# A change to a kernel

A Trainium2 kernel in raw Bass for eight cores. Each change is traced through the code before it is run; then its result is given, and at the end why.

## The inputs

From the reference program:

~~~python
kernel_name = 'mk_macaron_d1_jaxref_1024_81f2fd'
~~~

The reference program's inputs, by name, type and shape, before any split over the cores:

~~~text
L0_attn_hidden_states: float32 [8, 2048, 1024]
L0_attn_Wq: float32 [1024, 1024]
L0_attn_Wk: float32 [1024, 1024]
L0_attn_Wv: float32 [1024, 1024]
L0_attn_Wg1: float32 [128, 1024]
L0_attn_Wg2: float32 [1024, 128]
L0_attn_g_norm_weight: float32 [1024]
L0_attn_Wo: float32 [1024, 1024]
L0_ffn_q_w: float32 [1024, 1024]
L0_ffn_k_w: float32 [1024, 1024]
L0_ffn_v_w: float32 [64, 1024, 128]
L0_ffn_o_w: float32 [64, 128, 1024]
L0_ffn_sel_v_w: float32 [64, 1024]
L0_ffn_sel_o_w: float32 [64, 1024]
L0_ffn_route_scale: float32 [1]
~~~

## The kernel

This version passes the check below. Parts that the changes do not touch are left out, as marked.

~~~python
import contextlib
import numpy as np
import concourse.bass as bass
import concourse.mybir as mybir
from concourse.bass_utils import run_bass_kernel_spmd
F32 = mybir.dt.float32
BF16 = mybir.dt.bfloat16
AF = mybir.ActivationFunctionType
ALU = mybir.AluOpType
AX = mybir.AxisListType
T = 2048
D = 1024
H = 8
E = 8
NT = 16
ND = 8
NCH = 16
EPS_LN = 1e-5
EPS_GLA = 1e-5
SCALE_FFN = float(1.0 / np.sqrt(128.0))
SCALE_GLA = float(128.0 ** -0.5)
NEG_BIG = -1.0e30
class Signal:
    def __init__(self, handle, step):
        self.handle = handle
        self.step = step
        self.n = 0
    def on(self, instruction):
        instruction.then_inc(self.handle, self.step)
        self.n += 1
        return self.n
class Engine:
    def __init__(self, engine):
        self.e = engine
        self.past = {}
    def wait_ge(self, signal, count):
        if count > self.past.get(id(signal), 0):
            self.past[id(signal)] = count
            self.e.wait_ge(signal.handle, count * signal.step)
    def wait_bank(self, freed, bank):
        if bank in freed:
            self.wait_ge(*freed[bank])
COMPUTE_SIGNALS = (
    "cast",
    "ln_var", "ln_veps", "ln_lg", "ln_rstd", "ln_half", "ln_nmr", "ln_xst", "ln_tp", "ln_xn",
    "sel_ps", "sel_ev", "sig", "g_m1", "g_eq1", "g_mk", "g_m2", "g_f", "g_ge", "g_gp",
    "vgate", "ogate",
# ... lines 48 to 55 left out
DMA_SIGNALS = ("ident_in", "const_in", "stg0", "stg1", "gsc0", "gsc1", "gbc", "y_out")
class Pieces:
    def __init__(self):
        self.all = []
        self.groups = {}
    def add(self, name, pieces):
        first = len(self.all)
        for source, dest in pieces:
            self.all.append((source, dest))
        self.groups[name] = (first, len(self.all))
    def last(self, name):
        return self.groups[name][1]
def head_slices(din_t, dst, dst0, h):
    out = []
    for g in range(2):
        v = din_t.ap().rearrange("p (c j) -> p c j", c=ND)
        out.append((v[:, g * 4:(g + 1) * 4, h * 128:(h + 1) * 128],
                    dst[:, dst0 + g * 512:dst0 + (g + 1) * 512].rearrange("p (c j) -> p c j", c=4)))
    return out
def columns(din_t, col0, ncols, dst, dst0):
    return [(din_t.ap()[:, col0 + i * 512:col0 + (i + 1) * 512],
             dst[:, dst0 + i * 512:dst0 + (i + 1) * 512]) for i in range(ncols // 512)]
NSL = H * 4
SPLIT = NSL - 4
def prologue_groups(g):
    return [("sel", g), ("k", 0, g), ("q", 0, g)]
def lead_groups():
    return [("v", 0, i, eg) for i in range(2) for eg in range(2)]
# ... lines 84 to 123 left out
def final_groups():
    for j in range(5, 8):
        yield ("o", NSL - 2, j)
    yield ("den", NSL - 1)
    yield ("ctx", NSL - 1)
    for j in range(8):
        yield ("o", NSL - 1, j)
def bank_numbers():
    banks = {}
    for group in ([g for k in range(4) for g in prologue_groups(k)] + lead_groups()
                  + [g for n in range(NSL) for _, g in slot_groups(n)]
                  + list(final_groups())):
        if group[0] not in ("ctx", "gate"):
            banks[group] = len(banks) % 4
    return banks
NU = 16
def build_program():
    nc = bass.Bass("TRN2", target_bir_lowering=False)
    din = {}
    def inp(name, shape, dtype=F32):
        din[name] = nc.dram_tensor(name, list(shape), dtype, kind="ExternalInput")
    inp("x", [128, NT * D])
    inp("wq_t", [128, ND * D]); inp("wk_t", [128, ND * D]); inp("wv_t", [128, ND * D])
    inp("wg1_t", [128, ND * 128]); inp("wg2_t", [128, D]); inp("wo_t", [128, ND * D])
    inp("gnw", [128, ND])
    inp("fq_t", [128, ND * D]); inp("fk_t", [128, ND * D])
    inp("fv", [128, ND * H * D]); inp("fo", [128, H * E * D])
    inp("fsel_t", [128, ND * 128]); inp("route", [128, 1])
    inp("ident", [128, 128], BF16); inp("triu", [128, 128], BF16)
    inp("onesb", [128, 128], BF16); inp("onesf", [128, 128], F32)
    gsc = nc.dram_tensor("gsc", [2 * 4 * 64, 512], BF16)
    y = nc.dram_tensor("y", [128, NT * D], F32, kind="ExternalOutput")
    stk = contextlib.ExitStack()
    def sb(name, part, free, dt):
        return stk.enter_context(nc.sbuf_tensor(name, [part, free], dt))
    def psr(name, part, free, dt):
        return stk.enter_context(nc.psum_tensor(name, [part, free], dt))
    with stk:
        X = sb("X", 128, NT * D, F32)
        XN = sb("XN", 128, ND * T, BF16)
        ARN = sb("ARN", 128, 16384, BF16)
        WA = sb("WA", 128, 8192, BF16)
        WB = sb("WB", 128, 8192, BF16)
        QKW = sb("QKW", 128, 2048, BF16)
        STG = sb("STG", 128, 1024, F32)
        QH = sb("QH", 128, T, BF16)
        KH = sb("KH", 128, T, BF16)
        VH = sb("VH", 128, T, BF16)
        U1 = sb("U1", 128, T, F32)
        EXPT = sb("EXPT", 128, 1024, BF16)
        CTXH = sb("CTXH", 128, 1024, BF16)
        GTM = sb("GTM", 128, NT * 64, F32)
        GOTM = sb("GOTM", 128, NT * 64, BF16)
        GFMH = sb("GFMH", 128, 1024, BF16)
        SCR = sb("SCR", 128, 512, F32)
        SC2 = sb("SC2", 128, 512, F32)
        LNS = sb("LNS", 128, 64, F32)
        IDT = sb("IDT", 128, 128, BF16)
        TRIU = sb("TRIU", 128, 128, BF16)
        ONESB = sb("ONESB", 128, 128, BF16)
        ONESF = sb("ONESF", 128, 128, F32)
        VACC = sb("VACC", 128, 256, F32)
        CTXN = sb("CTXN", 128, 512, BF16)
        ROUTE = sb("ROUTE", 128, 1, F32)
        GNW = sb("GNW", 128, ND, F32)
        PSP = psr("psp", 128, 2048, F32)
        PSB = [PSP[:, i * 512:(i + 1) * 512] for i in range(4)] + [
            psr("psb4", 128, 512, F32)[:, :], psr("psb5", 128, 512, F32)[:, :]]
        PBB = [psr(f"pbb{i}", 128, 1024, BF16) for i in range(2)]
        G1 = KH
        class S:
            pass
        S.x_in = [Signal(stk.enter_context(nc.semaphore(f"x_in{i}")), 16) for i in range(NT)]
        (S.cast, S.ln_var, S.ln_veps, S.ln_lg, S.ln_rstd, S.ln_half, S.ln_nmr, S.ln_xst, S.ln_tp,
         S.ln_xn,
         S.sel_ps, S.sel_ev, S.sig, S.g_m1, S.g_eq1, S.g_mk, S.g_m2, S.g_f, S.g_ge, S.g_gp,
         S.vgate, S.ogate,
         S.gt_ps, S.gt_ev, S.qk_ps, S.qk_ev, S.qk0_ev, S.v_ps, S.vacc, S.vh, S.s_ps, S.es, S.ctx_ps,
         S.den, S.odd, S.dn_ps, S.lden, S.rden, S.cs, S.gctx, S.o_ps, S.o_ev,
         S.g1_ps, S.g1_ev, S.kp_ps, S.qp_ps, S.vp_ps, S.gp_ps, S.pq_ev, S.vev,
         S.ke, S.kcp, S.ksc, S.kcy, S.klz, S.kiz, S.qm,
         S.sc_ps, S.ptm, S.kt_ps, S.ktt, S.oc_ps, S.st_ps, S.spb, S.gb, S.og, S.gnws,
         S.sqb, S.sq_ps, S.ssq, S.iv, S.ivl, S.inv,
         S.wo_ps, S.wo_add) = (
            Signal(stk.enter_context(nc.semaphore(n)), 1) for n in COMPUTE_SIGNALS)
        S.ident_in, S.const_in, S.stg0, S.stg1, S.gsc0, S.gsc1, S.gbc, S.y_out = (
            Signal(stk.enter_context(nc.semaphore(n)), 16) for n in DMA_SIGNALS)
        S.stg = (S.stg0, S.stg1)
        S.gsc = (S.gsc0, S.gsc1)
        def gla_weights(idx):
            hp, kind = idx // 3, idx % 3
            slot = (idx % 4) * 2048
# ... lines 216 to 222 left out
        def big_buffer(f, item):
            return (WA[:, :], WB[:, :], ARN[:, 8192:16384])[(item + f) % 3]
        def value_weights(f, h):
            return big_buffer(f, 2 * h - 2 if h else -1)
        def output_weights(f, h):
            return ARN[:, 8192:16384] if (f, h) == (0, 7) else big_buffer(f, 2 * h + 1)
        def value_pieces(f, h):
            return [p for dc in range(ND)
                    for p in columns(din["fv"], dc * H * D + h * 1024, 1024, value_weights(f, h), dc * 1024)]
        def output_pieces(f, h):
            return columns(din["fo"], h * 8192, 8192, output_weights(f, h), 0)
        def head_pieces(h):
            return head_slices(din["fq_t"], QKW, 0, h) + head_slices(din["fk_t"], QKW, 1024, h)
        def slot_loads(f, n):
# ... lines 237 to 248 left out
            elif q4 < 3:
                if h + 2 < H:
                    out.append((("fv0", "fv1")[q4 - 1], f, h + 2))
                elif f == 0 and h + 1 == H:
                    out += [("gw", 2 * q4 - 2), ("gw", 2 * q4 - 1)]
            elif h + 1 < H:
# ... lines 255 to 258 left out
        FSEL = GFMH
# ... lines 260 to 270 left out
                contents["fo1", f, h] = output_pieces(f, h)[8:]
        for idx in range(12):
            contents["gw", idx] = gla_weights(idx)
        early = ((("fsel", 0), ("qk", 0, 0), ("fv0", 0, 0), ("fv1", 0, 0)),
                 (("fv0", 1, 0), ("fv1", 1, 0), ("qk", 1, 0), ("fsel", 1)))
        P = Pieces()
        for f in range(2):
            for name in early[f]:
                P.add(name, contents[name])
            for n in range(NSL):
                for name in slot_loads(f, n):
                    P.add(name, contents[name])
            if f == 0:
                P.add("wo1", contents["wo1"])
                for idx in range(4, 12):
                    P.add(("gw", idx), contents["gw", idx])
        BANK = bank_numbers()
        def FH(f, h):
            return f * H + h
        def FHQ(f, h, q4):
            return (f * H + h) * 4 + q4
        def GW(hp, kind):
            return ((hp * 3 + kind) % 4) * 2048
        def QS(u, z):
            return QH[:, (u % 2) * 1024 + z * 512:(u % 2) * 1024 + (z + 1) * 512]
        def EK(u, z):
            return (EXPT, CTXH)[u % 2][:, z * 512:(z + 1) * 512]
        def VS(u, i):
            return VH[:, (u % 2) * 1024 + i * 256:(u % 2) * 1024 + (i + 1) * 256]
        def KF(z):
            return U1[:, z * 512:(z + 1) * 512]
        def ZF(z):
            return U1[:, 1024 + z * 512:1024 + (z + 1) * 512]
        def CARRY(z):
            return LNS[:, z:z + 1]
        GNWS = LNS[:, 8:16]
        SSQ = LNS[:, 16:32]
        INV = LNS[:, 32:48]
        GB = (SCR, SC2)
        GTB = GTM[:, :].bitcast(BF16)
        def PTM(z):
            return GTB[:, z * 512:(z + 1) * 512]
        KTT = GTB[:, 1024:2048]
        def SQ(z):
            return GOTM[:, z * 512:(z + 1) * 512]
        def SPB(c):
            return GFMH[:, (c % 2) * 256:(c % 2 + 1) * 256]
        BA = PSB[0:2]
        BSC = PSB[2:4]
        BO = PSB[4:6]
        BKT = PBB[0]
        BST = PBB[1][:, :].bitcast(F32)
        def ES(r):
            return (EXPT[:, 0:512], EXPT[:, 512:1024], CTXH[:, 0:512], CTXH[:, 512:1024])[r % 4]
        UB = U1[:, :].bitcast(BF16)
        LNT = (VH[:, 0:1024], VH[:, 1024:2048], EXPT, CTXH)
        GSCR = ARN[:, 0:4096].bitcast(F32)
        GCTX = ARN[:, 0:4096]
        GBC = ARN[:, 4096:8192]
        RDEN = GOTM[:, :].bitcast(F32)
        DEN = (SCR, SC2)
        BS = PSB[4:6]
        BCTX = (PBB[0][:, :].bitcast(F32), PBB[1][:, :].bitcast(F32))
        def KHB(h):
            return KH[:, :] if h % 2 == 0 else UB[:, 2048:4096]
        def VHB(h):
            return VH[:, :] if h % 2 == 0 else UB[:, 0:2048]
        def QK0(f, wi, g):
            return f * 8 + 2 * g + 1 - wi
        def QKN(f, h, wi, g):
            return (f * (H - 1) + h - 1) * 8 + (1 - wi) * 4 + g
        def SL(f, n):
            return f * NSL + n
        def UZ(u, z):
            return u * 2 + z
        def den_count(f, n, t2):
            done = f * (SPLIT * 15 + (NSL - SPLIT) * 7)
            if n < SPLIT:
                return done + n * 15 + t2
            return done + SPLIT * 15 + (n - SPLIT) * 7 + t2 // 2
        def odd_count(f, n, t2):
            return (f * (NSL - SPLIT) + n - SPLIT) * 8 + (t2 - 1) // 2
        def ODD(n):
            return KH[:, (n % 2) * 1024:(n % 2 + 1) * 1024].bitcast(F32)
        def wait_summed(engine, f, n, t2):
            if n < 0:
                engine.wait_ge(S.den, den_count(f - 1, NSL, 0))
            elif n < SPLIT or t2 % 2 == 0:
                engine.wait_ge(S.den, den_count(f, n, max(1 + n // SPLIT, t2)))
            else:
                engine.wait_ge(S.odd, odd_count(f, n, max(3, t2)))
        def sp_program(e):
            sp = Engine(e)
            def load_x(i):
                S.x_in[i].on(sp.e.dma_start(X[:, i * D:(i + 1) * D], din["x"].ap()[:, i * D:(i + 1) * D]))
# ... lines 366 to 373 left out
        def pool_program(e):
            gp = Engine(e)
            def cast_piece(p):
                gp.wait_ge(S.stg[p % 2], p // 2 + 1)
                S.cast.on(gp.e.tensor_copy(P.all[p][1], STG[:, (p % 2) * 512:(p % 2 + 1) * 512]))
            def cast(name):
                for p in range(*P.groups[name]):
                    cast_piece(p)
            def wait_free(name):
                kind = name[0] if isinstance(name, tuple) else name
                if kind == "fv0":
# ... lines 385 to 389 left out
                    else:
                        gp.wait_ge(S.o_ps, FHQ(name[1], h - 1, 3) * 8 + 8)
                elif kind == "fo0" and name[2] == 0:
                    gp.wait_ge(S.wo_ps, 32 * name[1])
                elif kind == "fo0":
# ... lines 395 to 418 left out
            for f in range(2):
                if f == 1:
                    gp.wait_ge(S.vp_ps, NU * 2)
                    cast(("fv0", 1, 0))
                    cast(("fv1", 1, 0))
                    gp.wait_ge(S.gp_ps, NU * 2)
                    cast(("qk", 1, 0))
                    gp.wait_ge(S.oc_ps, NU * 2)
                    gp.wait_ge(S.spb, NU * 4)
                    cast(("fsel", 1))
                else:
# ... lines 430 to 449 left out
        def pe_program(e):
            pe = Engine(e)
            freed = {}
            def mm(out, lhsT, rhs, start, stop):
                return pe.e.matmul(out, lhsT, rhs, start=start, stop=stop, skip_group_check=True)
            def norm_tile(ln, i):
                pe.wait_ge(S.ident_in, 1)
                pe.wait_ge(S.ln_xst, ln * NT + i + 1)
                pe.wait_bank(freed, ("t", i % 2))
                for dc in range(ND):
                    last = pe.e.transpose(PBB[i % 2][:, dc * 128:(dc + 1) * 128],
                                          LNT[i % 4][:, dc * 128:(dc + 1) * 128],
                                          IDT[:, :])
                S.ln_tp.on(last)
                freed[("t", i % 2)] = (S.ln_xn, ln * NT + i + 1)
            def select_gates(f, g):
                b = BANK["sel", g]
# ... lines 467 to 518 left out
            def output_group(f, n, j):
                b = BANK["o", n, j]
                tl, dh = j // 2, j % 2
                w = output_weights(f, n // 4)
                pe.wait_ge(S.gctx, SL(f, n) * 4 + tl + 1)
                pe.wait_ge(S.cast, P.last(("fo1", f, n // 4)))
                pe.wait_bank(freed, b)
                for x in range(E):
                    last = mm(PSB[b], GCTX[:, x * 512 + tl * 128:x * 512 + (tl + 1) * 128],
                              w[:, x * 1024 + dh * 512:x * 1024 + (dh + 1) * 512], x == 0, x == E - 1)
                S.o_ps.on(last)
                freed[b] = (S.o_ev, SL(f, n) * 8 + j + 1)
            def group(f, g):
                if g[0] == "sel":
                    select_gates(f, g[1])
                elif g[0] in ("q", "k"):
                    head_group(f, "qk".index(g[0]), g[1], g[2])
                elif g[0] == "v":
                    expert_group(f, g[1], g[2], g[3])
                elif g[0] == "gt":
                    gate_transposes(f, g[1])
                elif g[0] == "den":
                    denominators(f, g[1])
                elif g[0] == "o":
                    output_group(f, g[1], g[2])
            def scores(f, r):
                n, t2 = r // NT, r % NT
                h, q4 = n // 4, n % 4
                if h == 0:
                    pe.wait_ge(S.qk0_ev, QK0(f, 1, t2 // 4) + 1)
                    pe.wait_ge(S.qk0_ev, QK0(f, 0, q4) + 1)
                else:
                    pe.wait_ge(S.qk_ev, QKN(f, h, 1, t2 // 4) + 1)
                    pe.wait_ge(S.qk_ev, QKN(f, h, 0, q4) + 1)
                pe.wait_bank(freed, 4 + r % 2)
                S.s_ps.on(mm(BS[r % 2], KHB(h)[:, t2 * 128:(t2 + 1) * 128],
                             QH[:, q4 * 512:(q4 + 1) * 512], True, True))
                freed[4 + r % 2] = (S.es, f * NSL * NT + r + 1)
            def context(f, r):
                n, t2 = r // NT, r % NT
                h = n // 4
                pe.wait_ge(S.es, f * NSL * NT + r + 1)
                pe.wait_ge(S.vh, FH(f, h) * NT + t2 + 1)
                if t2 == 0:
                    pe.wait_bank(freed, ("t", n % 2))
                last = mm(BCTX[n % 2], VHB(h)[:, t2 * 128:(t2 + 1) * 128], ES(r), t2 == 0, t2 == NT - 1)
                if t2 == NT - 1:
                    S.ctx_ps.on(last)
                    freed[("t", n % 2)] = (S.cs, SL(f, n) + 1)
            def ffn(f):
                for i in range(NT):
                    norm_tile(2 * f, i)
                    if i >= 4 and i % 4 < 3:
                        group(f, prologue_groups(i // 4 - 1)[i % 4])
                for g in prologue_groups(3) + lead_groups():
                    group(f, g)
                scores(f, 0)
                scores(f, 1)
                for n in range(NSL):
                    placed = slot_groups(n)
                    for t2 in range(NT):
                        r = n * NT + t2
                        if r + 2 < NSL * NT:
                            scores(f, r + 2)
                        for at, g in placed:
                            if at == t2:
                                group(f, g)
                        context(f, r)
                for g in final_groups():
                    group(f, g)
            def key_group(u, z):
                hp, q4 = u // 4, u % 4
                pe.wait_ge(S.cast, P.last(("gw", hp * 3)))
                pe.wait_bank(freed, z)
                w0 = GW(hp, 0) + z * 1024
                for dc in range(ND):
                    last = mm(BA[z], WA[:, w0 + dc * 128:w0 + (dc + 1) * 128],
                              XN[:, dc * T + q4 * 512:dc * T + (q4 + 1) * 512], dc == 0, dc == ND - 1)
                S.kp_ps.on(last)
                freed[z] = (S.ke, UZ(u, z) + 1)
            def query_group(u, z):
                hp, q4 = u // 4, u % 4
                pe.wait_ge(S.cast, P.last(("gw", hp * 3 + 1)))
                pe.wait_bank(freed, z)
                w0 = GW(hp, 1) + z * 1024
                for dc in range(ND):
                    last = mm(BA[z], WA[:, w0 + dc * 128:w0 + (dc + 1) * 128],
                              XN[:, dc * T + q4 * 512:dc * T + (q4 + 1) * 512], dc == 0, dc == ND - 1)
                S.qp_ps.on(last)
                freed[z] = (S.pq_ev, UZ(u, z) + 1)
            def value_group(u, g):
                hp, q4 = u // 4, u % 4
                pe.wait_ge(S.cast, P.last(("gw", hp * 3 + 2)))
                pe.wait_bank(freed, 2 + g)
                w0 = GW(hp, 2)
                for tl in range(2):
                    t0 = q4 * 512 + (2 * g + tl) * 128
                    for dc in range(ND):
                        last = mm(BSC[g][:, tl * 256:(tl + 1) * 256], XN[:, dc * T + t0:dc * T + t0 + 128],
                                  WA[:, w0 + dc * 256:w0 + (dc + 1) * 256], dc == 0, dc == ND - 1)
                S.vp_ps.on(last)
                freed[2 + g] = (S.vev, UZ(u, g) + 1)
# ... lines 621 to 646 left out
            def chunk(u, j):
                first = u % 4 == 0 and j == 0
                c = slice(j * 128, (j + 1) * 128)
                for z in range(2):
# ... lines 651 to 655 left out
                    last = mm(BO[z][:, c], VS(u, j)[:, zc], PTM(z)[:, c], True, first)
                    if not first:
                        pe.wait_ge(S.spb, u * 4 + j)
                        last = mm(BO[z][:, c], SPB(u * 4 + j - 1)[:, zc], QS(u, z)[:, c], False, True)
                    if j == 3:
                        S.oc_ps.on(last)
                        freed[4 + z] = (S.sqb, UZ(u, z) + 1)
                pe.wait_ge(S.ktt, u + 1)
                if first:
                    pe.wait_bank(freed, ("t", 1))
                for z in range(2):
                    zc = slice(z * 128, (z + 1) * 128)
                    last = mm(BST[:, zc], KTT[:, (z * 4 + j) * 128:(z * 4 + j + 1) * 128],
                              VS(u, j)[:, zc], first and z == 0, True)
                S.st_ps.on(last)
                freed[("t", 1)] = (S.spb, u * 4 + j + 1)
            def squares(u):
                pe.wait_bank(freed, 2)
                for j in range(4):
                    for z in range(2):
                        pe.wait_ge(S.sqb, UZ(u, z) + 1)
                        last = mm(BSC[0][:, j:j + 1], SQ(z)[:, j * 128:(j + 1) * 128], ONESB[:, 0:1],
                                  j == 0 and z == 0, True)
                S.sq_ps.on(last)
                freed[2] = (S.ssq, u + 1)
            def output_job(i, dh):
                n = i * 2 + dh
                pe.wait_ge(S.og, UZ(12 + i // 4, 1) + 1)
                pe.wait_ge(S.cast, P.last("wo1"))
                pe.wait_bank(freed, n % 4)
                for hh in range(H):
                    last = mm(PSB[n % 4], ARN[:, hh * T + i * 128:hh * T + (i + 1) * 128],
                              WB[:, hh * 1024 + dh * 512:hh * 1024 + (dh + 1) * 512], hh == 0, hh == H - 1)
                S.wo_ps.on(last)
                freed[n % 4] = (S.wo_add, n + 1)
            def gla():
                pe.wait_ge(S.cast, P.last("wg1"))
                for i in range(6):
                    norm_tile(1, i)
                for g in range(4):
                    for i in range(4 * g + 6, min(4 * g + 10, NT)):
                        norm_tile(1, i)
                    pe.wait_ge(S.ln_xn, NT + 4 * g + 4)
                    pe.wait_bank(freed, g % 2)
                    for dc in range(ND):
                        last = mm(BA[g % 2], QKW[:, dc * 128:(dc + 1) * 128],
                                  XN[:, dc * T + g * 512:dc * T + (g + 1) * 512], dc == 0, dc == ND - 1)
                    S.g1_ps.on(last)
                    freed[g % 2] = (S.g1_ev, g + 1)
                for z in range(2):
                    key_group(0, z)
                for z in range(2):
                    query_group(0, z)
                for g in range(2):
                    value_group(0, g)
                for u in range(NU):
                    more = u + 1 < NU
                    for z in range(2):
                        gate_group(u, z)
                    chunk_scores(u)
                    if more:
                        key_group(u + 1, 0)
                    chunk(u, 0)
                    if more:
                        key_group(u + 1, 1)
                    chunk(u, 1)
                    if u > 0:
                        squares(u - 1)
                    if more:
                        query_group(u + 1, 0)
                    chunk(u, 2)
                    if more:
                        query_group(u + 1, 1)
                    chunk(u, 3)
                    if more:
                        for g in range(2):
                            value_group(u + 1, g)
                for i in range(NT):
                    if i == 4:
                        squares(NU - 1)
                    for dh in range(2):
                        output_job(i, dh)
            ffn(0)
            gla()
            ffn(1)
        def act_program(e):
            act = Engine(e)
            def normalize_tile(ln, i):
                act.wait_ge(S.ln_nmr, ln * 4 + i // 4 + 1)
                act.wait_ge(S.ln_tp, ln * NT + (i - 3 if i > 3 else 0))
                S.ln_xst.on(act.e.activation(LNT[i % 4][:, :], X[:, i * D:(i + 1) * D],
                                             AF.Identity, bias=LNS[:, 32 + i:33 + i],
                                             scale=LNS[:, 48 + i:49 + i]))
            def deviation(ln, g):
                i0 = 4 * g
                rstd = LNS[:, 48 + i0:52 + i0]
                act.wait_ge(S.ln_veps, ln * 4 + g + 1)
                S.ln_lg.on(act.e.activation(rstd, rstd, AF.Ln))
                act.wait_ge(S.ln_lg, ln * 4 + g + 1)
                S.ln_rstd.on(act.e.activation(rstd, rstd, AF.Exp, scale=-0.5))
                act.wait_ge(S.ln_rstd, ln * 4 + g + 1)
            def evict_group(f, g):
                act.wait_ge(S.sel_ps, f * 4 + g + 1)
                S.sel_ev.on(act.e.copy(
                    U1[:, :].rearrange("p (s x) -> p s x", s=2)[:, :, g * 256:(g + 1) * 256].rearrange(
                        "p s (t c) -> p t s c", t=4),
                    PSB[BANK["sel", g]].rearrange("p (t s c) -> p t s c", t=4, s=2)))
                for wi in (1, 0):
                    act.wait_ge(S.qk_ps, f * H * 8 + 2 * g + 2 - wi)
                    S.qk0_ev.on(act.e.copy((QH, KH)[wi][:, g * 512:(g + 1) * 512],
                                           PSB[BANK["qk"[wi], 0, g]]))
            def sigmoid(f, k):
                act.wait_ge(S.sel_ev, f * 4 + 2 * k + 2)
                logits = U1[:, :].rearrange("p (s x) -> p s x", s=2)[:, :, k * 512:(k + 1) * 512]
                S.sig.on(act.e.activation(logits, logits, AF.Sigmoid))
            def reciprocal_denominators(f, n):
                act.wait_ge(S.dn_ps, SL(f, n) + 1)
                act.wait_ge(S.cs, SL(f, n))
                S.lden.on(act.e.activation(RDEN, PSB[BANK["den", n]], AF.Ln))
                act.wait_ge(S.lden, SL(f, n) + 1)
                S.rden.on(act.e.activation(RDEN, RDEN, AF.Exp, scale=-1.0))
            def store_gates(f, g):
                act.wait_ge(S.gt_ev, f * 4 + g + 1)
                row = (f * 4 + g) * 64
                S.gsc[g % 2].on(act.e.dma_start(gsc.ap()[row:row + 64, :],
                                                GFMH[0:64, (g % 2) * 512:(g % 2 + 1) * 512]))
            def spread_gates(f, n):
                h, q4 = n // 4, n % 4
                act.wait_ge(S.gsc[q4 % 2], f * 2 + q4 // 2 + 1)
                act.wait_ge(S.gctx, SL(f, n) * 4)
                row = (f * 4 + q4) * 64 + h * 8
                run = gsc.ap()[row:row + 8, :].rearrange("x t -> (x t)")
                S.gbc.on(act.e.dma_start(GBC, run.partition_broadcast(128)))
            def ffn(f):
                for g in range(4):
                    deviation(2 * f, g)
                    normalize_tile(2 * f, 4 * g)
                    normalize_tile(2 * f, 4 * g + 1)
                    if g > 1:
                        evict_group(f, g - 2)
                    normalize_tile(2 * f, 4 * g + 2)
                    normalize_tile(2 * f, 4 * g + 3)
                sigmoid(f, 0)
                evict_group(f, 2)
                evict_group(f, 3)
                sigmoid(f, 1)
                for n in range(NSL):
                    for t2 in range(NT):
                        r = SL(f, n) * NT + t2
                        act.wait_ge(S.s_ps, r + 1)
                        if t2 >= 4:
                            wait_summed(act, f, n, t2 - 4)
                        else:
                            wait_summed(act, f, n - 1, t2 + 12)
                        S.es.on(act.e.activation(ES(r), BS[r % 2], AF.Exp, scale=SCALE_FFN))
                        if t2 == 4 and n > 0:
                            reciprocal_denominators(f, n - 1)
                        if n == 0 and t2 in (11, 12):
                            store_gates(f, t2 - 11)
                        if n == 1 and t2 in (1, 2):
                            store_gates(f, t2 + 1)
                        if t2 == (8 if n else 13):
                            spread_gates(f, n)
                reciprocal_denominators(f, NSL - 1)
            def front(u):
                for z in range(2):
                    act.wait_ge(S.kp_ps, UZ(u, z) + 1)
                    act.wait_ge(S.kcp, UZ(u - 1, z) + 1)
                    act.wait_ge(S.ksc, UZ(u - 1, z) + 1)
                    S.ke.on(act.e.activation(KF(z), BA[z], AF.Exp))
                for z in range(2):
                    act.wait_ge(S.kcy, UZ(u, z) + 1)
                    S.klz.on(act.e.activation(ZF(z), ZF(z), AF.Ln))
                for z in range(2):
                    act.wait_ge(S.klz, UZ(u, z) + 1)
                    S.kiz.on(act.e.activation(ZF(z), ZF(z), AF.Exp, scale=-1.0))
            def inverse(q4):
                act.wait_ge(S.iv, q4 + 1)
                S.ivl.on(act.e.activation(INV[:, q4 * 4:(q4 + 1) * 4], INV[:, q4 * 4:(q4 + 1) * 4], AF.Ln))
                act.wait_ge(S.ivl, q4 + 1)
                S.inv.on(act.e.activation(INV[:, q4 * 4:(q4 + 1) * 4], INV[:, q4 * 4:(q4 + 1) * 4],
                                          AF.Exp, scale=-0.5))
            def queries(u):
                for z in range(2):
                    act.wait_ge(S.qp_ps, UZ(u, z) + 1)
                    S.pq_ev.on(act.e.activation(QS(u, z), BA[z], AF.Silu))
            def gla():
                for g in range(4):
                    deviation(1, g)
                    for i in range(4 * g, 4 * g + 4):
                        normalize_tile(1, i)
                front(0)
                queries(0)
                for u in range(NU):
                    for z in range(2):
                        act.wait_ge(S.gp_ps, UZ(u, z) + 1)
                        act.wait_ge(S.og, UZ(u - 1, z) + 1)
                        S.gb.on(act.e.activation(GB[z][:, 0:512], BA[z], AF.Silu))
                    if u + 1 < NU:
                        front(u + 1)
                    if u >= 13:
                        inverse(u - 13)
                    if u + 1 < NU:
                        queries(u + 1)
                    for z in range(2):
                        act.wait_ge(S.oc_ps, UZ(u, z) + 1)
                        act.wait_ge(S.og, UZ(u, z) + 1)
                        act.wait_ge(S.sq_ps, u)
                        S.sqb.on(act.e.activation(SQ(z), BO[z], AF.Square, scale=SCALE_GLA))
                inverse(3)
            S.ident_in.on(act.e.dma_start(IDT[:, :], din["ident"].ap()))
            for i in (0, 2, 4, 5, 6, 7, 8, 10, 12, 14):
                S.x_in[i].on(act.e.dma_start(X[:, i * D:(i + 1) * D], din["x"].ap()[:, i * D:(i + 1) * D]))
            for nm, dst in (("triu", TRIU), ("onesb", ONESB), ("onesf", ONESF),
                            ("route", ROUTE), ("gnw", GNW)):
                S.const_in.on(act.e.dma_start(dst[:, :], din[nm].ap()))
            ffn(0)
            gla()
            ffn(1)
            for i in range(NT):
                q4, tl = i // 4, i % 4
                act.wait_ge(S.o_ev, FHQ(1, H - 1, q4) * 8 + tl * 2 + 2)
                S.y_out.on(act.e.dma_start(y.ap()[:, i * D:(i + 1) * D], X[:, i * D:(i + 1) * D]))
            act.wait_ge(S.y_out, NT)
        def dve_program(e):
            dve = Engine(e)
            v = dve.e
            def statistics(ln, i):
                if ln == 0:
                    dve.wait_ge(S.x_in[i], 1)
                elif ln == 1:
                    dve.wait_ge(S.o_ev, FHQ(0, H - 1, i // 4) * 8 + (i % 4) * 2 + 2)
                else:
                    dve.wait_ge(S.wo_add, 2 * i + 2)
                st = SCR[:, (i % 2) * 12:(i % 2) * 12 + 12]
                dve.wait_ge(S.ln_var, ln * NT + i - 1)
                v.bn_stats(st[:, 0:6], X[:, i * D:i * D + 512])
                n = S.ln_half.on(v.bn_stats(st[:, 6:12], X[:, i * D + 512:(i + 1) * D]))
                dve.wait_ge(S.ln_half, n)
                S.ln_var.on(v.bn_aggr(LNS[:, 2 * i:2 * i + 2], st))
            def variance(ln, g):
                i0 = 4 * g
                mv = LNS[:, 2 * i0:2 * i0 + 8].rearrange("p (i k) -> p i k", k=2)
                rstd = LNS[:, 48 + i0:52 + i0].rearrange("p (i k) -> p i k", k=1)
                dve.wait_ge(S.ln_var, ln * NT + i0 + 4)
                S.ln_veps.on(v.tensor_scalar(rstd, mv[:, :, 1:2], EPS_LN, None, ALU.add))
            def shift(ln, g):
                i0 = 4 * g
                mv = LNS[:, 2 * i0:2 * i0 + 8].rearrange("p (i k) -> p i k", k=2)
                nmr = LNS[:, 32 + i0:36 + i0].rearrange("p (i k) -> p i k", k=1)
                rstd = LNS[:, 48 + i0:52 + i0].rearrange("p (i k) -> p i k", k=1)
                dve.wait_ge(S.ln_rstd, ln * 4 + g + 1)
                S.ln_nmr.on(v.scalar_tensor_tensor(nmr, mv[:, :, 0:1], -1.0, rstd, ALU.mult, ALU.mult))
            def place_tile(ln, i):
                dve.wait_ge(S.ln_tp, ln * NT + i + 1)
                dst = XN.ap().rearrange("p (c t) -> p c t", c=ND)[:, :, i * 128:(i + 1) * 128]
                S.ln_xn.on(v.tensor_copy(dst, PBB[i % 2].ap().rearrange("p (c q) -> p c q", c=ND)))
            def layernorm(ln):
                for i in range(4):
                    statistics(ln, i)
                variance(ln, 0)
                shift(ln, 0)
                for g in range(4):
                    for k in range(4):
                        if g < 3:
                            statistics(ln, 4 * g + 4 + k)
                        place_tile(ln, 4 * g + k)
                    if g < 3:
                        variance(ln, g + 1)
                        shift(ln, g + 1)
            def gates(f, half, k):
                done, to = ((S.vgate, GTM), (S.ogate, GOTM))[half]
                dve.wait_ge(S.sig, f * 2 + k + 1)
                if f == 0 and half == 0 and k == 0:
                    dve.wait_ge(S.const_in, 5)
                p, mk, ge = (b[:, :].rearrange("p (g e) -> p g e", e=8) for b in (
                    U1[:, half * 1024 + k * 512:half * 1024 + (k + 1) * 512], GSCR[:, 0:512], GSCR[:, 512:1024]))
                m1, m2, w = (SC2[:, j * 64:(j + 1) * 64] for j in range(3))
                m13, m23, w3 = (m.rearrange("p (g o) -> p g o", o=1) for m in (m1, m2, w))
                dve.wait_ge(S.g_m1, S.g_m1.on(v.reduce_max(m13, p, AX.X)))
                dve.wait_ge(S.g_eq1, S.g_eq1.on(
                    v.tensor_tensor(mk, p, m13.to_broadcast([128, 64, 8]), ALU.is_equal)))
                dve.wait_ge(S.g_mk, S.g_mk.on(
                    v.scalar_tensor_tensor(mk, mk, NEG_BIG, p, ALU.mult, ALU.add)))
                dve.wait_ge(S.g_m2, S.g_m2.on(v.reduce_max(m23, mk, AX.X)))
                dve.wait_ge(S.g_f, S.g_f.on(v.tensor_tensor(w, m1, m2, ALU.add)))
                dve.wait_ge(S.g_ge, S.g_ge.on(
                    v.tensor_tensor(ge, p, m23.to_broadcast([128, 64, 8]), ALU.is_ge)))
                dve.wait_ge(S.g_f, S.g_f.on(v.tensor_scalar(w, w, 1e-9, None, ALU.max)))
                n = S.g_gp.on(v.tensor_tensor(ge, ge, p, ALU.mult))
                dve.wait_ge(S.g_f, S.g_f.on(v.reciprocal(w, w)))
                dve.wait_ge(S.g_f, S.g_f.on(
                    v.tensor_tensor(w, w, ROUTE[:, 0:1].to_broadcast([128, 64]), ALU.mult)))
                dve.wait_ge(S.g_gp, n)
                done.on(v.tensor_tensor(to[:, k * 512:(k + 1) * 512].rearrange("p (g e) -> p g e", e=8), ge,
                                        w3.to_broadcast([128, 64, 8]), ALU.mult))
            def evict_gates(f, g):
                dve.wait_ge(S.gt_ps, f * 4 + g + 1)
                dve.wait_ge(S.gsc[g % 2], f * 2 + g // 2)
                S.gt_ev.on(v.tensor_copy(GFMH[0:64, (g % 2) * 512:(g % 2 + 1) * 512],
                                         PSB[BANK["gt", g]].bitcast(BF16)[0:64, 0:512]))
            def evict_head(f, wi, h, g):
                dve.wait_ge(S.qk_ps, FH(f, h) * 8 + (1 - wi) * 4 + g + 1)
                dst = QH[:, :] if wi == 0 else KHB(h)
                if wi == 0:
                    dve.wait_ge(S.s_ps, (SL(f, (h - 1) * 4 + g) + 1) * NT)
                S.qk_ev.on(v.tensor_copy(dst[:, g * 512:(g + 1) * 512], PSB[BANK["qk"[wi], h, g]]))
            def value_tile(f, h, i):
                n = (FH(f, h) * NT + i) * 8
                vacc = (VACC[:, 0:128], VACC[:, 128:256])
                dve.wait_ge(S.vh, FH(f, h) * NT + i)
                dve.wait_ge(S.vgate, f * 2 + i // 8 + 1)
# ... lines 968 to 989 left out
            def gate_context(tl):
                c = slice(tl * 128, (tl + 1) * 128)
                S.gctx.on(v.tensor_tensor(
                    GCTX.rearrange("p (x t) -> p x t", x=E)[:, :, c],
                    CTXN[:, c].rearrange("p (o t) -> p o t", o=1).to_broadcast([128, E, 128]),
                    GBC.rearrange("p (x t) -> p x t", x=E)[:, :, c], ALU.mult))
# ... lines 996 to 1004 left out
            def join_sums(f, n):
                dve.wait_ge(S.den, den_count(f, n, 14))
                dve.wait_ge(S.odd, odd_count(f, n, 15))
                S.odd.on(v.tensor_tensor(ODD(n), ODD(n), DEN[n % 2][:, 0:512], ALU.add))
            def out_add(f, n, j):
                ti, dh = (n % 4) * 4 + j // 2, j % 2
                dve.wait_ge(S.o_ps, SL(f, n) * 8 + j + 1)
                x = X[:, ti * D + dh * 512:ti * D + (dh + 1) * 512]
                S.o_ev.on(v.scalar_tensor_tensor(x, PSB[BANK["o", n, j]], 0.5, x, ALU.mult, ALU.add))
            def group(f, g):
                if g[0] == "gate":
                    gates(f, g[1], g[2])
                elif g[0] in ("q", "k"):
                    evict_head(f, "qk".index(g[0]), g[1], g[2])
                elif g[0] == "v" and g[3] == 1:
                    value_tile(f, g[1], g[2])
                elif g[0] == "gt":
                    evict_gates(f, g[1])
                elif g[0] == "ctx":
                    gated_context(f, g[1])
                    if g[1] < SPLIT:
                        for tl in range(4):
                            gate_context(tl)
                elif g[0] == "o":
                    out_add(f, g[1], g[2])
            def ffn(f):
                layernorm(2 * f)
                gates(f, 0, 0)
                for g in lead_groups():
                    group(f, g)
                for n in range(SPLIT):
                    for _, g in slot_groups(n):
                        group(f, g)
                for n in range(SPLIT, NSL):
                    placed = slot_groups(n)
                    for t2 in range(NT):
                        for at, g in placed:
                            if at == t2:
                                group(f, g)
                        if t2 % 2 and t2 > 1:
                            add_odd(f, n, t2)
                        if n > SPLIT and 4 <= t2 < 8:
                            gate_context(t2 - 4)
                    join_sums(f, n)
                for g in final_groups():
                    group(f, g)
                    if g[0] == "ctx":
                        for tl in range(4):
                            gate_context(tl)
# ... lines 1054 to 1057 left out
                    dve.wait_ge(S.kcy, UZ(u - 1, z) + 1)
                S.ksc.on(v.tensor_tensor_scan(ZF(z), ONESF[:, 0:1].to_broadcast([128, 512]), KF(z),
                                              CARRY(z) if u % 4 else 0.0, ALU.mult, ALU.add))
                S.kcp.on(v.tensor_copy(EK(u, z), KF(z)))
                dve.wait_ge(S.ksc, UZ(u, z) + 1)
                S.kcy.on(v.tensor_copy(CARRY(z), ZF(z)[:, 511:512]))
            def normalize_query(u, z):
                dve.wait_ge(S.kiz, UZ(u, z) + 1)
                dve.wait_ge(S.pq_ev, UZ(u, z) + 1)
                S.qm.on(v.tensor_tensor(QS(u, z), QS(u, z), ZF(z), ALU.mult))
            def evict_values(u, g):
                dve.wait_ge(S.vp_ps, UZ(u, g) + 1)
                S.vev.on(v.tensor_copy(VH[:, (u % 2) * 1024 + g * 512:(u % 2) * 1024 + (g + 1) * 512], BSC[g]))
            def state_copy(u, j):
                dve.wait_ge(S.st_ps, u * 4 + j + 1)
                S.spb.on(v.tensor_copy(SPB(u * 4 + j), BST[:, 0:256]))
            def sum_squares(u):
                hp, q4 = u // 4, u % 4
                ssq = SSQ[:, q4 * 4:(q4 + 1) * 4]
                dve.wait_ge(S.sq_ps, u + 1)
                if hp == 0:
                    S.ssq.on(v.tensor_copy(ssq, BSC[0][:, 0:4]))
                else:
                    dve.wait_ge(S.ssq, u - 3)
                    S.ssq.on(v.tensor_tensor(ssq, ssq, BSC[0][:, 0:4], ALU.add))
                if hp == 3:
                    dve.wait_ge(S.ssq, u + 1)
                    S.iv.on(v.tensor_scalar(INV[:, q4 * 4:(q4 + 1) * 4], ssq, 1.0 / D, EPS_GLA,
                                            ALU.mult, ALU.add))
            def output_add(i, dh):
                n = i * 2 + dh
                dve.wait_ge(S.wo_ps, n + 1)
                dve.wait_ge(S.inv, i // 4 + 1)
                x = X[:, i * D + dh * 512:i * D + (dh + 1) * 512]
                S.wo_add.on(v.scalar_tensor_tensor(x, PSB[n % 4], INV[:, i:i + 1], x, ALU.mult, ALU.add))
            def gla():
                layernorm(1)
                dve.wait_ge(S.ln_xn, 2 * NT)
                S.gnws.on(v.tensor_scalar(GNWS, GNW[:, :], SCALE_GLA, None, ALU.mult))
                for g in range(4):
                    dve.wait_ge(S.g1_ps, g + 1)
                    S.g1_ev.on(v.tensor_copy(G1[:, g * 512:(g + 1) * 512], BA[g % 2]))
                for z in range(2):
                    scan(0, z)
                for z in range(2):
                    normalize_query(0, z)
                for g in range(2):
                    evict_values(0, g)
                for u in range(NU):
                    more = u + 1 < NU
                    dve.wait_ge(S.kt_ps, u + 1)
                    S.ktt.on(v.tensor_copy(KTT, BKT[:, :]))
                    for z in range(2):
                        dve.wait_ge(S.sc_ps, UZ(u, z) + 1)
                        S.ptm.on(v.tensor_tensor(
                            PTM(z).rearrange("p (j t) -> p j t", j=4),
                            BSC[z].rearrange("p (j t) -> p j t", j=4),
                            TRIU[:, :].rearrange("p (o t) -> p o t", o=1).to_broadcast([128, 4, 128]), ALU.mult))
                    state_copy(u, 0)
                    if more:
                        scan(u + 1, 0)
                    state_copy(u, 1)
                    if more:
                        scan(u + 1, 1)
                    if u > 0:
                        sum_squares(u - 1)
                    state_copy(u, 2)
                    state_copy(u, 3)
                    for z in range(2):
                        h = (u // 4) * 2 + z
                        o = ARN[:, h * T + (u % 4) * 512:h * T + (u % 4 + 1) * 512]
                        dve.wait_ge(S.oc_ps, UZ(u, z) + 1)
                        dve.wait_ge(S.gb, UZ(u, z) + 1)
                        dve.wait_ge(S.gnws, 1)
                        S.og.on(v.scalar_tensor_tensor(o, BO[z], GNWS[:, h:h + 1], GB[z][:, 0:512],
                                                       ALU.mult, ALU.mult))
                    if more:
                        evict_values(u + 1, 0)
                        for z in range(2):
                            normalize_query(u + 1, z)
                        evict_values(u + 1, 1)
                for i in range(NT):
                    if i == 4:
                        sum_squares(NU - 1)
                    for dh in range(2):
                        output_add(i, dh)
            ffn(0)
            gla()
            ffn(1)
        with nc.Block() as blk:
            @blk.tensor
            def _(t):
                pe_program(t)
            @blk.vector
            def _(v):
                dve_program(v)
            @blk.scalar
            def _(s):
                act_program(s)
            @blk.gpsimd
            def _(g):
                pool_program(g)
            @blk.sync
            def _(s):
                sp_program(s)
    return nc
def _prep_host(inputs):
    import ml_dtypes
    f = np.ascontiguousarray
    x = np.asarray(inputs["L0_attn_hidden_states"], dtype=np.float32)
    def fm_w(wt):
        w = np.asarray(wt, dtype=np.float32).T
        din_, dout = w.shape
        return f(w.reshape(din_ // 128, 128, dout).transpose(1, 0, 2).reshape(128, -1))
    shared = {
        "wq_t": fm_w(inputs["L0_attn_Wq"]),
        "wk_t": fm_w(inputs["L0_attn_Wk"]),
        "wv_t": fm_w(inputs["L0_attn_Wv"]),
        "wg1_t": fm_w(inputs["L0_attn_Wg1"]),
        "wg2_t": f(np.asarray(inputs["L0_attn_Wg2"], dtype=np.float32).T),
        "wo_t": fm_w(inputs["L0_attn_Wo"]),
# ... lines 1179 to 1204 left out
def kernel(**inputs):
    in_maps = _prep_host(inputs)
    nc = build_program()
    res = run_bass_kernel_spmd(nc, in_maps, core_ids=list(range(8)))
    outs = []
    for r in res.results:
        yb = np.asarray(r["y"])
        outs.append(yb.reshape(128, NT, D).transpose(1, 0, 2).reshape(T, D))
    return np.stack(outs, axis=0)
~~~

## The check

Each version is built for the chip and then run in the instruction-level simulator with its race detector on. The run must end, and the outputs must be finite and agree with the reference within bounds. A version can fail by a data race, a semaphore race, a deadlock, NaN or inf, wrong values, a read of memory that it has not written, or a refusal by the build. The simulator fills memory that was never written with NaN and refuses most reads of bytes that still belong to an earlier tile.

## Change 1, to the kernel above

~~~diff
--- before.py
+++ after.py
@@ -177,7 +177,7 @@
         GFMH = sb("GFMH", 128, 1024, BF16)
         SCR = sb("SCR", 128, 512, F32)
         SC2 = sb("SC2", 128, 512, F32)
-        LNS = sb("LNS", 128, 64, F32)
+        LNS = sb("LNS", 128, 152, F32)
         IDT = sb("IDT", 128, 128, BF16)
         TRIU = sb("TRIU", 128, 128, BF16)
         ONESB = sb("ONESB", 128, 128, BF16)
@@ -303,6 +303,10 @@
             return U1[:, 1024 + z * 512:1024 + (z + 1) * 512]
         def CARRY(z):
             return LNS[:, z:z + 1]
+        MV = LNS[:, 64:96]
+        NMR = LNS[:, 96:112]
+        RSTD = LNS[:, 112:128]
+        STATS = (LNS[:, 128:140], LNS[:, 140:152])
         GNWS = LNS[:, 8:16]
         SSQ = LNS[:, 16:32]
         INV = LNS[:, 32:48]
@@ -567,6 +571,8 @@
                     freed[("t", n % 2)] = (S.cs, SL(f, n) + 1)
             def ffn(f):
                 for i in range(NT):
+                    if f == 1 and i < 8:
+                        output_tile(i + 8)
                     norm_tile(2 * f, i)
                     if i >= 4 and i % 4 < 3:
                         group(f, prologue_groups(i // 4 - 1)[i % 4])
@@ -688,6 +694,11 @@
                               WB[:, hh * 1024 + dh * 512:hh * 1024 + (dh + 1) * 512], hh == 0, hh == H - 1)
                 S.wo_ps.on(last)
                 freed[n % 4] = (S.wo_add, n + 1)
+            def output_tile(i):
+                if i == 4:
+                    squares(NU - 1)
+                for dh in range(2):
+                    output_job(i, dh)
             def gla():
                 pe.wait_ge(S.cast, P.last("wg1"))
                 for i in range(6):
@@ -730,11 +741,8 @@
                     if more:
                         for g in range(2):
                             value_group(u + 1, g)
-                for i in range(NT):
-                    if i == 4:
-                        squares(NU - 1)
-                    for dh in range(2):
-                        output_job(i, dh)
+                for i in range(8):
+                    output_tile(i)
             ffn(0)
             gla()
             ffn(1)
@@ -744,11 +752,10 @@
                 act.wait_ge(S.ln_nmr, ln * 4 + i // 4 + 1)
                 act.wait_ge(S.ln_tp, ln * NT + (i - 3 if i > 3 else 0))
                 S.ln_xst.on(act.e.activation(LNT[i % 4][:, :], X[:, i * D:(i + 1) * D],
-                                             AF.Identity, bias=LNS[:, 32 + i:33 + i],
-                                             scale=LNS[:, 48 + i:49 + i]))
+                                             AF.Identity, bias=NMR[:, i:i + 1],
+                                             scale=RSTD[:, i:i + 1]))
             def deviation(ln, g):
-                i0 = 4 * g
-                rstd = LNS[:, 48 + i0:52 + i0]
+                rstd = RSTD[:, 4 * g:4 * g + 4]
                 act.wait_ge(S.ln_veps, ln * 4 + g + 1)
                 S.ln_lg.on(act.e.activation(rstd, rstd, AF.Ln))
                 act.wait_ge(S.ln_lg, ln * 4 + g + 1)
@@ -887,23 +894,21 @@
                     dve.wait_ge(S.o_ev, FHQ(0, H - 1, i // 4) * 8 + (i % 4) * 2 + 2)
                 else:
                     dve.wait_ge(S.wo_add, 2 * i + 2)
-                st = SCR[:, (i % 2) * 12:(i % 2) * 12 + 12]
+                st = STATS[i % 2]
                 dve.wait_ge(S.ln_var, ln * NT + i - 1)
                 v.bn_stats(st[:, 0:6], X[:, i * D:i * D + 512])
                 n = S.ln_half.on(v.bn_stats(st[:, 6:12], X[:, i * D + 512:(i + 1) * D]))
                 dve.wait_ge(S.ln_half, n)
-                S.ln_var.on(v.bn_aggr(LNS[:, 2 * i:2 * i + 2], st))
+                S.ln_var.on(v.bn_aggr(MV[:, 2 * i:2 * i + 2], st))
             def variance(ln, g):
-                i0 = 4 * g
-                mv = LNS[:, 2 * i0:2 * i0 + 8].rearrange("p (i k) -> p i k", k=2)
-                rstd = LNS[:, 48 + i0:52 + i0].rearrange("p (i k) -> p i k", k=1)
-                dve.wait_ge(S.ln_var, ln * NT + i0 + 4)
+                mv = MV[:, 8 * g:8 * g + 8].rearrange("p (i k) -> p i k", k=2)
+                rstd = RSTD[:, 4 * g:4 * g + 4].rearrange("p (i k) -> p i k", k=1)
+                dve.wait_ge(S.ln_var, ln * NT + 4 * g + 4)
                 S.ln_veps.on(v.tensor_scalar(rstd, mv[:, :, 1:2], EPS_LN, None, ALU.add))
             def shift(ln, g):
-                i0 = 4 * g
-                mv = LNS[:, 2 * i0:2 * i0 + 8].rearrange("p (i k) -> p i k", k=2)
-                nmr = LNS[:, 32 + i0:36 + i0].rearrange("p (i k) -> p i k", k=1)
-                rstd = LNS[:, 48 + i0:52 + i0].rearrange("p (i k) -> p i k", k=1)
+                mv = MV[:, 8 * g:8 * g + 8].rearrange("p (i k) -> p i k", k=2)
+                nmr = NMR[:, 4 * g:4 * g + 4].rearrange("p (i k) -> p i k", k=1)
+                rstd = RSTD[:, 4 * g:4 * g + 4].rearrange("p (i k) -> p i k", k=1)
                 dve.wait_ge(S.ln_rstd, ln * 4 + g + 1)
                 S.ln_nmr.on(v.scalar_tensor_tensor(nmr, mv[:, :, 0:1], -1.0, rstd, ALU.mult, ALU.mult))
             def place_tile(ln, i):
@@ -912,11 +917,15 @@
                 S.ln_xn.on(v.tensor_copy(dst, PBB[i % 2].ap().rearrange("p (c q) -> p c q", c=ND)))
             def layernorm(ln):
                 for i in range(4):
+                    if ln == 2:
+                        add_tile(i + 4)
                     statistics(ln, i)
                 variance(ln, 0)
                 shift(ln, 0)
                 for g in range(4):
                     for k in range(4):
+                        if ln == 2 and g < 2:
+                            add_tile(4 * g + 8 + k)
                         if g < 3:
                             statistics(ln, 4 * g + 4 + k)
                         place_tile(ln, 4 * g + k)
@@ -1090,6 +1099,11 @@
                 dve.wait_ge(S.inv, i // 4 + 1)
                 x = X[:, i * D + dh * 512:i * D + (dh + 1) * 512]
                 S.wo_add.on(v.scalar_tensor_tensor(x, PSB[n % 4], INV[:, i:i + 1], x, ALU.mult, ALU.add))
+            def add_tile(i):
+                if i == 4:
+                    sum_squares(NU - 1)
+                for dh in range(2):
+                    output_add(i, dh)
             def gla():
                 layernorm(1)
                 dve.wait_ge(S.ln_xn, 2 * NT)
@@ -1136,11 +1150,8 @@
                         for z in range(2):
                             normalize_query(u + 1, z)
                         evict_values(u + 1, 1)
-                for i in range(NT):
-                    if i == 4:
-                        sum_squares(NU - 1)
-                    for dh in range(2):
-                        output_add(i, dh)
+                for i in range(4):
+                    add_tile(i)
             ffn(0)
             gla()
             ffn(1)
~~~

### Trace

1. The diff, hunk by hunk.
 - `LNS` grows from 64 to 152 fp32 columns.
 - New views: `MV` 64:96, `NMR` 96:112, `RSTD` 112:128, `STATS` 128:140 and 140:152.
 - PE `ffn`: for f == 1 and i < 8, `output_tile(i + 8)` goes before `norm_tile(2, i)`. It uses PSUM banks `n % 4`, `S.wo_ps` and `freed`.
 - PE: `output_tile` is defined, and `gla` now ends with tiles 0..7 only.
 - ACT: `normalize_tile` and `deviation` use `NMR` and `RSTD`.
 - DVE: `statistics`, `variance` and `shift` use `STATS`, `MV`, `NMR` and `RSTD`.
 - DVE `layernorm(2)`: `add_tile(i + 4)` before the first four statistics, then `add_tile(4 * g + 8 + k)` for g < 2.
 - DVE: `add_tile` is defined, and `gla` ends with tiles 0..3 only.

2. Space. Bytes per partition:
 - X 65536, XN 32768, ARN 32768, WA and WB 32768: 163840.
 - QKW and STG 8192, QH/KH/VH 12288, U1 8192: 192512.
 - EXPT and CTXH 4096, GTM 4096, GOTM and GFMH 4096, SCR and SC2 4096: 208896.
 - LNS 608, the three bf16 constants 768, ONESF 512, VACC 1024, CTXN 1024, ROUTE 4, GNW 32: 212868.

 The Trainium skill's SBUF page gives about 208 KiB usable, which is 212992. The sum fits with 124 bytes to spare; rounding ROUTE up to 32 bytes still leaves 96. Tight, but inside.

3. New views: who writes them first? `bn_stats` writes st[:, 0:6] and st[:, 6:12], and `bn_aggr` reads all 12 after `dve.wait_ge(S.ln_half, n)`. The first half's `bn_stats` has no increment of its own, but the second follows it on the same engine, as in the old code. `MV` is written by `bn_aggr` before `variance` waits `S.ln_var`. `RSTD` is written by `variance`, then by ACT after `S.ln_veps`. `NMR` is written by `shift` and read after `S.ln_nmr`. Every read has a writer under the same columns.

4. Does the move remove a clash that the interleave needs gone? `INV` is LNS 32:48, where the old shift output lay, and `SSQ` is 16:32, where the old means lay. `output_add` reads `INV[:, i:i + 1]` up to tile 15 while LN 2 runs. The new views start at 64, so they do not meet `INV`, `SSQ` or `GNWS`. Moving the statistics out of `SCR` also keeps them off `GB[0]`. No conflict here.

5. LNT reuse: `VH`, `EXPT` and `CTXH` are overwritten by `normalize_tile(2, 0)` to `normalize_tile(2, 3)` after `S.ln_nmr` reaches 9. That follows `variance(2, 0)`, behind `add_tile(7)`, which waits `S.wo_ps` 16. The PE issues that matmul after every `chunk` and, by the Trainium skill's TensorE page, matmuls complete in program order. So the old PE readers are done. DVE's own writes of `VH` (`vev`) were needed by those same PE groups.

6. First tiles across the engine boundary. PE in `gla` does tiles 0..7, with `squares(15)` at i = 4. DVE in `gla` adds tiles 0..3, then `layernorm(2)` starts with `add_tile(4)`, which calls `sum_squares(15)`. That gives `S.ssq` 16, which frees bank 2 for n = 10, and `S.iv` 4, which ACT's `inverse(3)` awaits. Tile 4 uses n = 8, 9 on banks 0 and 1, and these wait `S.wo_add` 5 and 6. These trips move forward.

7. PE `ffn(1)`, i = 0..3: `output_tile(8..11)`, n = 16..23, each bank waiting for the add of n − 4. DVE adds 8..11 in g = 0, with k = 0..3, each before `statistics(2, 4 + k)` and `place_tile(2, k)`. PE at i = 2 needs `freed[("t", 0)]` = ln_xn 33, from `place_tile(2, 0)`, which DVE reaches after `add_tile(8)`, already produced. `shift(2, 1)` needs `deviation(2, 1)` on ACT, which follows normalize tiles 0..3. Those wait `S.ln_tp` 2 * NT, already reached. Progress continues.

8. PE at i = 4: `output_tile(12)`, n = 24, 25 on banks 0 and 1, then `norm_tile(2, 4)`, then `group(1, prologue_groups(0)[0])`, which is `("sel", 0)`. What bank is that? `bank_numbers` counts from `prologue_groups(0)`: ("sel", 0) → 0, ("k", 0, 0) → 1, ("q", 0, 0) → 2, ("sel", 1) → 3. The sel group therefore fills bank 0, after `S.wo_add` 25. The rest of `select_gates` is left out, but `b = BANK["sel", g]` is printed, and so is the only reader of that result: ACT's `evict_group`, which reads `PSB[BANK["sel", g]]` and increments `S.sel_ev`.

9. PE at i = 5: `output_tile(13)`, n = 26, 27 on banks 2 and 3, `norm_tile(2, 5)`, then ("k", 0, 0) into bank 1. PE at i = 6 begins with `output_tile(14)`: n = 28, and 28 % 4 = 0. Bank 0 still holds the gate logits of `("sel", 0)`. With the bank protocol, `pe.wait_bank(freed, 0)` now asks for `S.sel_ev` = 1 * 4 + 0 + 1 = 5.

10. When does ACT produce `S.sel_ev` 5? In ACT's `ffn(1)` loop, `if g > 1: evict_group(f, g - 2)` first runs at g = 2, after `deviation(2, 2)` and normalize tiles 8 and 9. `deviation(2, 2)` opens with `act.wait_ge(S.ln_veps, ln * 4 + g + 1)` = 11.

11. When does DVE produce `S.ln_veps` 11? `variance(2, 2)` runs at the end of the g = 1 trip of `layernorm(2)`. In that trip k = 0..3 does `add_tile(12)`, `add_tile(13)`, `add_tile(14)`, `add_tile(15)`. `add_tile(14)` calls `output_add(14, 0)`, which waits `S.wo_ps` for n + 1 = 29.

12. When does PE produce `S.wo_ps` 29? It is the increment of `output_job(14, 0)`, n = 28, which stands at bank 0 in step 9. The ring: PE waits `S.sel_ev` 5 from ACT; ACT waits `S.ln_veps` 11 from DVE; DVE waits `S.wo_ps` 29 from PE. No other increments of these three counts exist: `S.sel_ev` comes from `evict_group` only, `S.ln_veps` from `variance` only, `S.wo_ps` from `output_job` only.

13. Could the left-out line of `select_gates` not set `freed[0]`? Then n = 28 would wait only for `S.wo_add` 25 and overwrite the logits before ACT reads them. But the old order needs that entry too: ("k", 0, 1) falls on bank 0 (index 4) and must wait for the eviction of ("sel", 0). Every printed group sets `freed[b]` to its evictor's signal. A hang is the reading consistent with the passing version, where no output tile stood between sel 0 and its eviction.

14. Remaining places: n = 29 on bank 1 and n = 30 on bank 2 would meet the same fate against ("k", 0, 0) and ("q", 0, 0), but n = 28 comes first. The first pass, f = 0, has no `output_tile` and runs as before with the new columns. `place_tile` into XN is safe from `output_job`, which reads ARN and WB.

15. Weighing: space closes with 124 bytes, the new columns have writers, and LNT reuse is ordered. The ring of steps 9 to 12 depends on no timing: each engine's stream is in order, and the three waits close on each other on every schedule. The one unseen element is the `freed` entry of `select_gates`; without it a bank 0 overwrite would be a fault as well. The forecast is a deadlock in the second feed-forward's layernorm, at output tile 14.

Verdict before the run: it deadlocks (chance of passing: 3 in 100).

### Result

The version was refused by the build.

~~~text
AssertionError: ran out of SBUF while allocating tensor ROUTE (dt.float32[128, 1]); need 4B, have 0B (base=229344, top=229344)
  line 1218, in kernel: nc = build_program()
  line 187, in build_program: ROUTE = sb("ROUTE", 128, 1, F32)
  line 158, in sb: return stk.enter_context(nc.sbuf_tensor(name, [part, free], dt))
~~~

## Trying a fix

The message puts base and top at 229344 when `ROUTE` asks for 4 bytes. The tensors before it, through `CTXN`, sum to 212832, so the first began at 16512, 128 above the 16384 of scratch; step 2 took 212992 as usable. Widening `LNS` to 152 columns added 352 bytes and used all that remained for `ROUTE` and `GNW`. A repair must give bytes back. `RSTD` can keep columns 48:64, clear of `INV`, and `STATS` can stay in `SCR`: its last `GB[0]` reader is complete before `statistics(2, 0)`, since `sum_squares(15)` in `add_tile(4)` waits `S.sq_ps` 16, which stands behind `S.sqb` and `S.og`. `LNS` then needs 112 columns. Behind the refusal stands the ring of steps 9 to 12, so both engines must finish tiles 8..15 before `("sel", 0)` takes bank 0: two tiles per trip, over four trips.

~~~diff
--- before.py
+++ after.py
@@ -178,5 +178,5 @@
         SCR = sb("SCR", 128, 512, F32)
         SC2 = sb("SC2", 128, 512, F32)
-        LNS = sb("LNS", 128, 152, F32)
+        LNS = sb("LNS", 128, 112, F32)
         IDT = sb("IDT", 128, 128, BF16)
         TRIU = sb("TRIU", 128, 128, BF16)
@@ -306,6 +306,6 @@
         MV = LNS[:, 64:96]
         NMR = LNS[:, 96:112]
-        RSTD = LNS[:, 112:128]
-        STATS = (LNS[:, 128:140], LNS[:, 140:152])
+        RSTD = LNS[:, 48:64]
+        STATS = (SCR[:, 0:12], SCR[:, 12:24])
         GNWS = LNS[:, 8:16]
         SSQ = LNS[:, 16:32]
@@ -572,6 +572,7 @@
             def ffn(f):
                 for i in range(NT):
-                    if f == 1 and i < 8:
-                        output_tile(i + 8)
+                    if f == 1 and i < 4:
+                        output_tile(2 * i + 8)
+                        output_tile(2 * i + 9)
                     norm_tile(2 * f, i)
                     if i >= 4 and i % 4 < 3:
@@ -925,6 +926,7 @@
                 for g in range(4):
                     for k in range(4):
-                        if ln == 2 and g < 2:
-                            add_tile(4 * g + 8 + k)
+                        if ln == 2 and g == 0:
+                            add_tile(2 * k + 8)
+                            add_tile(2 * k + 9)
                         if g < 3:
                             statistics(ln, 4 * g + 4 + k)
~~~

The allocation before `ROUTE` falls by 160 bytes, enough for `ROUTE` and `GNW`. PE trip i needs the adds of tiles 2i + 6 and 2i + 7, which DVE makes before `place_tile(2, i - 1)`, so the new pairing closes no ring. Bank 0 is free for `("sel", 0)` after `S.wo_add` 29. The remaining risk is an ordering in left-out Pool lines that relied on all output tiles preceding the layernorm. Chance of passing: 86 in 100.

The patched version passed the check.

The run confirms that `LNS` at 112 columns fits and that the reordered tiles finish; it was not made on a chip. The patch cures the refusal. The tile hunks were not tested alone. "both engines must finish tiles 8..15" is too strong: calling `evict_group(1, 0)` on ACT after normalize tile 7 and before the wait for `S.ln_veps` 11 would also break the ring. Evicting `("sel", 0)` alone there would not be enough, since n = 29 would then wait in the same way for the eviction of `("k", 0, 0)` from bank 1. Given up: statistics outside `SCR`, and output tiles spread over eight trips.

## Why change 1 failed

The deciding rule is that nothing may be allocated beyond the build's own limit. It comes from the message and is tighter than the approximate figure on the Trainium skill's SBUF page: 160 bytes less. Before the change, with `LNS` at 64 columns, 352 bytes were left for the 36 of the two last tensors.

The ring has a rule of its own: a PSUM bank that waits for its eviction cannot take a new group when that eviction waits, through other engines, for that same group. Before the change every output tile was issued before `("sel", 0)` took its bank, so no such wait could arise.

On a chip. The build refuses this version, so no program exists and nothing reaches a chip.

The trace in hindsight. Step 2 went wrong. Its total of 212868 is right, but it treated "about 208 KiB usable" as an exact 212992 and wrote "Tight, but inside". A margin of 124 bytes cannot be read off an approximate figure. The printed code gave a warning: 352 bytes were being added to a kernel whose earlier total was already 212516, only 476 under that figure. Step 15 then repeated "space closes with 124 bytes".

Steps 8 to 12 describe a ring that the build's refusal kept from being run. Recounted, it stands in the printed lines, given the `freed` entry that step 13 infers. The patched version does not have it: output tiles 8 to 15 are issued in PE trips 0 to 3 and added in the g = 0 trip of `layernorm(2)`, so `S.wo_ps` 29 no longer depends on `S.sel_ev` 5. No run showed the ring by itself.

To carry over. When a change enlarges or adds an SBUF tensor in a nearly full raw Bass kernel, do not call it fitting on a margin of a few hundred bytes against the approximate 208 KiB: here the allocator offered 212832 bytes. Check whether the new columns could lie in a tensor that is idle at that time.
